# First layer norm moved from the preamble into the step loop, one pair at a time through a single PSUM bank, with start-up loads rearranged

A Trainium2 kernel in raw Bass, reviewed for correctness before it was run.

## The reference

~~~python
import numpy as np
import jax
import jax.numpy as jnp
def _softmax(x, axis=-1):
    return jax.nn.softmax(x, axis=axis)
def _gelu(x):
    return jax.nn.gelu(x, approximate=True)
def _silu(x):
    return jax.nn.silu(x)
def _sigmoid(x):
    return jax.nn.sigmoid(x)
def _layernorm(x, axis=-1, eps=1e-05):
    m = jnp.mean(x, axis=axis, keepdims=True)
    v = jnp.var(x, axis=axis, keepdims=True)
    return (x - m) / jnp.sqrt(v + eps)
def _scatter_add(tgt, idx, src, axis=0):
    return tgt.at[idx].add(src)
def _segment_sum(src, seg, n):
    return jax.ops.segment_sum(src, seg, n)
kernel_name = 'mk_adj_preln_d2_adj_r2_0a3ae3'
def setup_inputs(seed: int=0):
    np.random.seed(seed)
    _w = jnp.asarray
    def _rec_inputs():
        import jax
        import jax.numpy as jnp
        _gk = jax.random.key(seed)
        x = -9.806e-05 + 1 * jax.random.normal(jax.random.fold_in(_gk, 1), (4096, 64), jnp.float32)
        _a = jax.random.bernoulli(jax.random.fold_in(_gk, 2), 0.000976562, (4096, 4096))
        _a = jnp.logical_or(_a, jnp.swapaxes(_a, -1, -2))
        _a = jnp.logical_or(_a, jnp.eye(4096, dtype=bool))
        adj = _a.astype(jnp.int32)
        return (x, adj)
    x, adj = _rec_inputs()
    def _L0_gnn_setup():
        import jax, jax.numpy as jnp
        import numpy as np
        ALPHA = 0.2
        NEG_BIG = -9000000000000000.0
        key = jax.random.key(seed)
        k1, k2, k3, k4, k5 = jax.random.split(key, 5)
        N, M, F_in, F_out = (4096, 4096, 64, 64)
        item_embs = jax.random.normal(k1, (N, F_in), dtype=jnp.float32)
        entity_embs = jax.random.normal(k2, (M, F_in), dtype=jnp.float32)
        adj = jax.random.randint(k3, (N, M), 0, 2, dtype=jnp.int32)
        W = jax.random.normal(k4, (F_in, F_out), dtype=jnp.float32)
        a = jax.random.normal(k5, (2 * F_out, 1), dtype=jnp.float32)
        return {'item_embs': item_embs, 'entity_embs': entity_embs, 'adj': adj, 'W': W, 'a': a}
    _L0_gnn_all = _L0_gnn_setup()
    _L0_gnn_in = {k: v for k, v in _L0_gnn_all.items() if k in ('entity_embs', 'W', 'a')}
    del _L0_gnn_all
    def _L1_gnn_setup():
        import jax, jax.numpy as jnp
        import numpy as np
        N = 8192
        D = 64
        key = jax.random.key(seed)
        kx, ka = jax.random.split(key)
        x = jax.random.normal(kx, (N, D), dtype=jnp.float32)
        adj = jax.random.randint(ka, (N, N), 0, 2, dtype=jnp.int32)
        return {'x': x, 'adj': adj}
    _L1_gnn_all = _L1_gnn_setup()
    _L1_gnn_in = {k: v for k, v in _L1_gnn_all.items() if k in ()}
    del _L1_gnn_all
    return {'x': x, 'adj': adj, 'L0_gnn_entity_embs': _L0_gnn_in['entity_embs'], 'L0_gnn_W': _L0_gnn_in['W'], 'L0_gnn_a': _L0_gnn_in['a']}
def reference(x, adj, L0_gnn_entity_embs, L0_gnn_W, L0_gnn_a):
    import jax
    import jax.numpy as jnp
    def _L0_gnn_ref(item_embs, entity_embs, adj, W, a):
        import jax, jax.numpy as jnp
        import numpy as np
        ALPHA = 0.2
        NEG_BIG = -9000000000000000.0
        F_out = W.shape[1]
        Wh = item_embs @ W
        We = entity_embs @ W
        a1 = a[:F_out, 0]
        a2 = a[F_out:, 0]
        scores = (Wh @ a1)[:, None] + (We @ a2)[None, :]
        e = jnp.where(scores > 0, scores, ALPHA * scores)
        e = jnp.where(adj > 0, e, NEG_BIG)
        attention = jax.nn.softmax(e, axis=1)
        entity_emb_weighted = attention @ entity_embs
        h_prime = entity_emb_weighted + item_embs
        return jax.nn.elu(h_prime)
    def _L1_gnn_ref(x, adj):
        import jax, jax.numpy as jnp
        import numpy as np
        N = 8192
        D = 64
        a = (adj == 1).astype(x.dtype)
        return jnp.matmul(a, x) + x
    h = jnp.maximum(_layernorm(x, axis=-1), 0.0)
    x = x + _L0_gnn_ref(h, L0_gnn_entity_embs, adj, L0_gnn_W, L0_gnn_a)
    h = jnp.maximum(_layernorm(x, axis=-1), 0.0)
    x = x + _L1_gnn_ref(h, adj)
    return x
_drawn_inputs = setup_inputs
def setup_inputs(seed=0):
    import zlib
    import numpy as np
    out = dict(_drawn_inputs(seed))
    spreads = {}
    factors = {}
    for name, (base, spread) in spreads.items():
        noise = np.random.default_rng([zlib.crc32(name.encode()), seed]).standard_normal(out[name].shape)
        drawn = base * np.exp(spread * noise) if base else spread * noise
        out[name] = jnp.asarray(drawn.astype(out[name].dtype))
    for name, factor in factors.items():
        out[name] = (out[name] * factor).astype(out[name].dtype)
    return out
~~~

## The kernel before

This version passed the check below.

Parts that the change does not touch are left out, as marked.

~~~python
from contextlib import ExitStack
import concourse.bass as bass
from concourse import mybir
P = 128
F32 = mybir.dt.float32
BF16 = mybir.dt.bfloat16
FP8 = mybir.dt.float8e4
I32 = mybir.dt.int32
U16 = mybir.dt.uint16
ALU = mybir.AluOpType
ACT = mybir.ActivationFunctionType
X = mybir.AxisListType.X
ALPHA = 0.2
EPS = 1e-5
HALF = 512
SUB = HALF // P
HALVES = (1, 1, 2, 2, 2)
CHUNK = 2048
RING = 23
YS = 4
KC = 32
STEPS = 18
SHIFT = 13
BASE = 6
ROUND = 1.5 * 2.0 ** 23
FLOOR = 16.0
ORDER = ((0, 0), (0, 1), (1, 0), (1, 1), (2, 0), (2, 1), (3, 0), (3, 1),
# ... lines 28 to 30 left out
PIECE_AT = (78, 82, 87, 91, 96, 100, 105, 109, 114, 118, 123, 127, 131, 135, 140, 144, 149, 154)
PIECES = len(PIECE_AT)
VISITS = (1, 3, 5, 7)
OPENS = (0, 2, 4, 6, 8, 10, 12, 14)
PART_AT = (116, 120, 150)
EDGES = 4
RINGED = 16
def graph_layers(nc, adj_t, xt, ent, w_t, a_cols, eye, out, N, M, D):
    NB = len(HALVES)
    NH = N // HALF
    NP = NH // 2
    NT = M // P
    IT = N // P
    NQ = NT // 4
    first = [sum(HALVES[:b]) for b in range(NB + 1)]
    chunk0 = [f * NQ for f in first]
    NC = chunk0[NB]
    STEPS_ALL = NB * NT
# ... lines 49 to 54 left out
    def step_of(p):
        b = block_of(p)
        return b * NT + (p - chunk0[b]) * tiles(b)
    def step_past(p):
        return step_of(p) + tiles(block_of(p))
    def landed_at(q):
        n = max(0, int((q - 8) * 2.2) - 3) if q < 32 else 0
        return max(n, step_past(q - RING) + 5) if q >= RING else n
    def sum_at(b, k):
        n = landed_at(chunk0[b] + (k + 1) * HALVES[b] - 1) + 1
        return max(n, read_at(b - 1) + 2) if b >= 2 else n
    def read_at(b):
        return sum_at(b, NQ - 1) + 1
    SROWS = [(8,), (14, 18), (13, 15), (13, 15)]
    TURN = [max(read_at(b + 1) - b * NT + d, SROWS[b][-1] + 3) for b, d in ((0, 2), (1, 2), (2, 1), (3, 1))]
    LARGEST = [t + 2 for t in TURN]
    SHIFTS = [t + 3 for t in TURN]
    VROWS = [SHIFTS[0] + 2, SHIFTS[1] + 1, SHIFTS[2] + 1, SHIFTS[3] + 1]
    FIN = [dict(den=1, inv=2, bc=3, t=5, e=6, c=8, xc=9, sq=10, var=11, vs=12, h=15, hi=16, r=18, mid=19, lo=21)]
    FIN += [dict(den=1, inv=2, bc=3, t=4, e=4, c=6, xc=7, sq=7, var=8, vs=9, h=11, hi=11, r=12, mid=12, lo=14)
            ] * (NB - 2)
    LONE_AT = 6
    ctx = ExitStack()
    with ctx:
        def sb(name, shape, dt):
            return ctx.enter_context(nc.sbuf_tensor(name, shape, dt))
        def ps(name, shape, dt=F32):
            return ctx.enter_context(nc.psum_tensor(name, shape, dt))
        def sem(name):
            return ctx.enter_context(nc.semaphore(name))
        am = sb("am", [P, RING, CHUNK], BF16)
        edge = sb("edge", [P, EDGES, 2 * CHUNK], FP8)
        part = sb("part", [P, NP, HALF], F32)
        yp = sb("yp", [P, YS, 2 * HALF], F32)
        s8b = sb("s8b", [P, 2, 2 * HALF], F32)
        vx = sb("vx", [P, 2, 2 * HALF], BF16)
        gmax = sb("gmax", [P, 2 * HALF], F32)
        xs = sb("xs", [P, NP, HALF], F32)
        h0 = sb("h0", [P, NP, HALF], F32)
        enta = sb("enta", [P, NT, D + 1], F32)
        h3 = sb("h3", [P, IT, 3 * D], BF16)
# ... lines 96 to 242 left out
        def lanes(b):
            return slice(first[b] % 2 * D, first[b] % 2 * D + HALVES[b] * D)
        def pair(b):
            return first[b] // 2
        def natural(b):
            at = slice(first[b] * SUB, first[b + 1] * SUB)
            return rs[:, 0:HALVES[b] * SUB * D].rearrange("p (t d) -> p t d", d=D), at
        OWN = [v for v, (p, j) in enumerate(ORDER) if j // 2 == p]
        def own_at(v):
            return PIECE_AT[v] - 2
        block = ctx.enter_context(nc.Block())
        @block.sync
        def _(sp):
            sp.dma_start(enta[:], ent).then_inc(ld_ent, 16)
            sp.dma_start(mats[:], eye).then_inc(ld_eye, 16)
            sp.dma_start(xs[:], xt).then_inc(ld_x, 16)
            for p in range(NP):
                sp.wait_ge(out_ready, p + 1)
                sp.dma_start(out[p], yp[:, p, 0:HALF]).then_inc(out_done, 16)
            sp.wait_ge(out_done, 16 * NP)
        @block.gpsimd
        def _(pool):
            g = nc.gpsimd
            steps = [0]
            def link(ins):
                steps[0] += 1
                ins.then_inc(pool_chain, 1)
                pool.wait_ge(pool_chain, steps[0])
            def load(q):
                if q == 18:
                    pool.wait_ge(m2_ready, 1)
                if q == 22:
                    pool.wait_ge(wrow_ps, 1)
                if q >= RING:
                    pool.wait_ge(y_made, step_past(q - RING))
                pool.dma_start(am[:, q % RING], adj_t[q]).then_inc(landed[q % RING], 16)
            def load_edges(v):
                p, j = ORDER[v]
                if v >= RINGED:
                    pool.wait_ge(y_made, step_past(ring_chunk(v)))
                elif v >= EDGES:
                    pool.wait_ge(piece_done, v - EDGES + 1)
# ... lines 285 to 293 left out
            g.iota(krow[:], [[1, KC]], base=0, channel_multiplier=0,
                   allow_small_or_imprecise_dtypes=True).then_inc(consts, 1)
            for k in range(P // KC):
                link(g.iota(wk[k * KC:(k + 1) * KC], [[0, 1]], base=1, channel_multiplier=1,
                            allow_small_or_imprecise_dtypes=True))
            g.tensor_scalar(wk[:], wk[:], float(STEPS), 0.0, ALU.mult, ALU.add).then_inc(consts, 1)
            g.memset(onesf[:], 1.0).then_inc(consts, 1)
            g.memset(onesb[:], 1.0).then_inc(consts, 1)
            g.memset(unit[:], 1.0).then_inc(consts, 1)
# ... lines 303 to 307 left out
            for q in range(4):
                load(q)
            pool.wait_ge(w1_sb, 1)
            g.tensor_tensor(w8[:], onesf[:], w1c[:].to_broadcast([P, P]), ALU.mult).then_inc(w8_ready, 1)
            pool.wait_ge(ld_eye, 16)
            link(g.tensor_tensor(w8s[:], w1c[:].to_broadcast([P, 2]), mean2, ALU.mult))
            g.tensor_scalar(w8s[:], w8s[:], float(D), 0.0, ALU.mult, ALU.add).then_inc(w8_ready, 1)
            def spread_out(p):
                pool.wait_ge(var0_sb, p + 1)
                link(g.tensor_scalar(rstd0[:, p], rstd0[:, p], 1.0, EPS, ALU.mult, ALU.add))
                link(g.tensor_tensor(rstd0[:, p], rstd0[:, p], mhalf[:], ALU.pow))
                g.tensor_tensor(yp[:, p].rearrange("p (t k) -> p t k", k=P),
                                eyef.unsqueeze(1).to_broadcast([P, 2 * SUB, P]),
                                rstd0[:, p].unsqueeze(2).to_broadcast([P, 2 * SUB, P]), ALU.mult).then_inc(sd_ready, 1)
            for q in range(4, 8):
                load(q)
            for p in range(NP):
                spread_out(p)
                for q in range(8 + 2 * p, 10 + 2 * p):
                    load(q)
            pool.wait_ge(esum_sb, 1)
            def third(k, dst):
                return g.tensor_tensor(dst, esp[:, 0], eyef[:, k:k + 1].to_broadcast([P, D + 1]), ALU.mult)
            w = 2 * (D + 1)
            link(g.tensor_tensor(ta[:, 0:w], ta[:, 0:w], ta[:, w:2 * w], ALU.add))
            link(g.tensor_tensor(esum[:, 0], ta[:, 0:D + 1], ta[:, D + 1:w], ALU.add))
# ... lines 334 to 343 left out
            def deviations(b):
                pool.wait_ge(var_sb, b + 1)
                link(g.tensor_scalar(rstd[:], rstd[:], 1.0, EPS, ALU.mult, ALU.add))
                g.tensor_tensor(rstd[:], rstd[:], mhalf[:], ALU.pow).then_inc(rstd_ready, 1)
            def own(w):
                p, j = ORDER[w]
                at = j % 2 * HALF
                pool.wait_ge(eyeb_ready, 1)
                pool.wait_ge(edges_in[w], 32 if p == 0 else 16)
                for i in range(SUB):
                    e = edges(w)[:, i, at + i * P:at + (i + 1) * P]
                    g.tensor_tensor(e, e, eyeb[:], ALU.add, saturate=False).then_inc(own_ready, 1)
            def edges_at(v):
                if v >= RINGED:
                    return max(116 + 3 * (v - RINGED), step_past(ring_chunk(v)))
                return PIECE_AT[v - EDGES] + 5 if v >= EDGES else PIECE_AT[v] - 16
            q, v = 16, 0
            for n in range(STEPS_ALL):
                b, jt = n // NT, n % NT
                while q < NC and (q < RING or step_past(q - RING) <= n):
                    load(q)
                    q += 1
                while v < len(ORDER) and edges_at(v) <= n:
                    load_edges(v)
                    v += 1
                if b >= 1 and jt == FIN[b - 1]["vs"] + 1:
                    deviations(b - 1)
                for w in OWN:
                    if w < PIECES and n == own_at(w):
                        own(w)
            for w in range(v, len(ORDER)):
# ... lines 375 to 377 left out
            deviations(NB - 1)
            for w in OWN[6:]:
                own(w)
        @block.scalar
        def _(act):
            sc = nc.scalar
            act.dma_start(wt_sb[:], w_t).then_inc(ld_w, 16)
            act.dma_start(a_sb[:], a_cols).then_inc(ld_w, 16)
            act.wait_ge(wrow_ps, 1)
            sc.copy(wrow[:], turned[:, 0:D]).then_inc(wrow_sb, 1)
            sc.activation(w1c[:], turned[:, D:D + 1], ACT.Copy, scale=1 - ALPHA).then_inc(w1_sb, 1)
            act.wait_ge(ld_eye, 16)
            sc.copy(eyeb[:], eyef).then_inc(eyeb_ready, 1)
            def s_rows(b, h):
                i = h - first[b]
                act.wait_ge(srow_ps, h + 1)
                if b >= 2 and i == 0:
                    act.wait_ge(y_made, (b - 1) * NT)
                sc.copy(s8b[:, b % 2, i * HALF:(i + 1) * HALF], bank_s(b, i)).then_inc(s8_ready, 1)
            def v_rows(b, h):
                i = h - first[b]
                act.wait_ge(vrow_ps, h + 1)
                if b >= 2 and i == 0:
                    act.wait_ge(am_ready, chunk0[b - 1])
                    act.wait_ge(lone_ready, b - 1)
                sc.copy(vx[:, b % 2, i * HALF:(i + 1) * HALF], bank_s(b, i)).then_inc(vx_ready, 1)
            def sums_out(b):
                act.wait_ge(pv_done, (b + 1) * NT)
                if b >= 1:
                    act.wait_ge(inv_ps, b)
                    act.wait_ge(a_ready, b)
                else:
                    act.wait_ge(zeroed, 1)
                for h in range(first[b], first[b + 1]):
                    s = h % 2
                    sc.copy(rows[D + s * 32:D + s * 32 + 1], acc(h)[D:D + 1, :]).then_inc(den_sb, 1)
                for h in range(first[b], first[b + 1]):
                    s = h % 2
                    sc.copy(num[s * D:(s + 1) * D], acc(h)[0:D, :]).then_inc(num_sb, 1)
            def negatives(b):
                act.wait_ge(a_ready, b + 1)
                sc.activation(tm[:], ta[:], ACT.Relu, scale=-1.0).then_inc(neg_ready, 1)
                act.wait_ge(neg_ready, b + 1)
                sc.activation(tm[:], tm[:], ACT.Exp, scale=-1.0).then_inc(expm_ready, 1)
            def squares(b):
                act.wait_ge(xc_ps, b + 1)
                sc.activation(tm[:], turned, ACT.Square).then_inc(sq_ready, 1)
                sc.activation(ta[:], turned, ACT.Relu).then_inc(relu_ready, 1)
            def variances(b):
                act.wait_ge(var_ps, b + 1)
                if b >= 1:
                    act.wait_ge(hh_ready, b)
                sc.copy(rstd[:], rowp[:, 0:2 * SUB]).then_inc(var_sb, 1)
            def highs(b):
                hh, at = natural(b)
                act.wait_ge(hh_ready, b + 1)
                sc.copy(h3[:, at, 0:D], hh).then_inc(hi_ready, 1)
            def middles(b):
                hh, at = natural(b)
                act.wait_ge(rest_ready, b + 1)
                sc.copy(h3[:, at, D:2 * D], hh).then_inc(mid_ready, 1)
            def move_out(k):
                act.wait_ge(piece_done, VISITS[k] + 1)
                sc.copy(part[:, k], pb[:, 3]).then_inc(part_ready, 1)
            for p in range(NP):
                act.wait_ge(x0_ps, p + 1)
                sc.activation(yp[:, p, 0:HALF], pb[:, p], ACT.Square).then_inc(x0_sq, 1)
                sc.activation(h0[:, p], pb[:, p], ACT.Relu).then_inc(x0_relu, 1)
                act.wait_ge(var0_ps, p + 1)
                sc.copy(rstd0[:, p].rearrange("p (s c) -> p c s", s=2),
                        rowp[:, p * 2 * SUB:(p + 1) * 2 * SUB].rearrange("p (c s) -> p c s", s=2)
                        ).then_inc(var0_sb, 1)
            def s_cols(pairs, src):
                sc.copy(s8c[:, pairs.start * 2 * SUB:pairs.stop * 2 * SUB].rearrange("p (u s c) -> p u c s", s=2, c=SUB),
                        src.rearrange("p (u c s) -> p u c s", c=SUB, s=2)).then_inc(s_col, 1)
            act.wait_ge(esum_ps, 1)
            sc.copy(ta[:, 0:4 * (D + 1)], pa[:, 1, 0:4 * (D + 1)]).then_inc(esum_sb, 1)
            s_rows(0, 0)
            act.wait_ge(s8c_ps, 1)
            s_cols(slice(0, 1), pb[:, 0, 0:2 * SUB])
            v_rows(0, 0)
            act.wait_ge(tb_ready, 1)
            for n in range(STEPS_ALL):
                b, jt = n // NT, n % NT
                act.wait_ge(y_made, n + 1)
                y = yp[:, n % YS, 0:width(b)]
                sc.activation(y, y, ACT.Exp, bias=tbias[:, jt:jt + 1]).then_inc(exp_done, 1)
                if n == 3:
                    act.wait_ge(s8c_ps, 2)
                    s_cols(slice(1, NP), pb[:, 3, 0:(NP - 1) * 2 * SUB])
                if b >= 1:
                    f = FIN[b - 1]
                    if jt == f["den"]:
                        sums_out(b - 1)
                    if jt == f["e"]:
                        negatives(b - 1)
# ... lines 474 to 479 left out
                    if jt == f["mid"]:
                        middles(b - 1)
                for k, v in enumerate(VISITS):
                    if n == PIECE_AT[v] + 5:
                        move_out(k)
                if b + 1 < NB:
                    for i, h in enumerate(range(first[b + 1], first[b + 2])):
                        if jt == SROWS[b][i] + 1:
                            s_rows(b + 1, h)
# ... lines 489 to 497 left out
        def _(dve):
# ... lines 499 to 501 left out
                steps[0] += 1
                ins.then_inc(dve_chain, 1)
                dve.wait_ge(dve_chain, steps[0])
            def normed(p):
                dve.wait_ge(rstd0_ps, p + 1)
                dve.wait_ge(x0_relu, p + 1)
                v.tensor_tensor(h0[:, p], h0[:, p], pb[:, p], ALU.mult).then_inc(h0_ready, 1)
            dve.wait_ge(ld_w, 32)
            v.tensor_copy(arep, a_sb[:, 1:2].to_broadcast([D, P])).then_inc(arep_ready, 1)
            dve.wait_ge(wrow_sb, 1)
            dve.wait_ge(ld_ent, 16)
            link(v.tensor_tensor(prod, enta[:, :, 0:D], wrow[:].unsqueeze(1).to_broadcast([P, NT, D]), ALU.mult))
            link(v.tensor_reduce(tcol[:], prod, X, ALU.add))
            v.tensor_reduce(m2[:, 0:1], tcol[:], X, ALU.max)
            link(v.tensor_reduce(m2[:, 2:3], tcol[:], X, ALU.min))
            v.tensor_scalar(m2[:, 1:2], m2[:, 2:3], -1.0, None, ALU.mult).then_inc(m2_ready, 1)
            v.tensor_scalar(t8neg[:], tcol[:], ALPHA - 1.0, None, ALU.mult)
            dve.wait_ge(m2t_ps, 1)
            link(v.tensor_reduce(r2[:], turned[0:2, 2 * P:3 * P], X, ALU.max))
            v.tensor_scalar(d2[:], eyef[0:2, 0:2], r2[:], None, ALU.mult).then_inc(d2_ready, 1)
            dve.wait_ge(lim_ps, 1)
            link(v.tensor_copy(lim[:, 0:2], turned[:, 3 * P:3 * P + 2]))
# ... lines 524 to 538 left out
            v.tensor_tensor(gtab[:], gtab[:], pw[:].bitcast(F32).unsqueeze(2).to_broadcast([P, NT, KC]),
                            ALU.mult).then_inc(gtab_ready, 1)
            link(v.tensor_scalar(lim[:, 5:6], lim[:, 2:3], 1.0 / ((KC - 1.0) * STEPS), None, ALU.mult))
            link(v.tensor_scalar(lim[:, 6:7], lim[:, 5:6], -1.5 * STEPS + 0.5 - BASE / SHIFT + 0.05, None, ALU.mult))
# ... lines 543 to 546 left out
            def read_sums(b):
                W = width(b)
                sums = pa[:, 0:HALVES[b]].rearrange("p k i -> p (k i)").bitcast(I32)
                dve.wait_ge(g_done, (b + 1) * NQ)
                if b >= 1:
                    dve.wait_ge(gt_ps, first[b])
                link(v.tensor_scalar(gmax[:, 0:W], sums, wk[:], None, ALU.min))
                v.scalar_tensor_tensor(out=gmax[:, 0:W], in0=sums, scalar=2.0 ** -23 / SHIFT, in1=gmax[:, 0:W],
                                       op0=ALU.mult, op1=ALU.add).then_inc(gmax_ready, 1)
            def largest(b, h):
                i = h - first[b]
                dve.wait_ge(gt_ps, h + 1)
                v.tensor_reduce(um[:, i * SUB:(i + 1) * SUB], bank_t(b, i).rearrange("p (c k) -> p c k", k=P),
                                X, ALU.max).then_inc(um_ready, 1)
            def shifts(b):
                s = HALVES[b] * SUB
                dve.wait_ge(um_ready, first[b + 1])
                dve.wait_ge(s_col, 1 if b <= 1 else 2)
                v.tensor_scalar(vq[:, 3, 0:s], um[:, 0:s], STEPS / 2.0, -3e38, ALU.is_ge, ALU.mult)
                link(v.tensor_scalar(vq[:, 0, 0:s], um[:, 0:s], lim[:, 5:6], lim[:, 7:8], ALU.mult, ALU.add))
                link(v.tensor_tensor(vq[:, 1, 0:s], vq[:, 0, 0:s], s8c[:, first[b] * SUB:first[b + 1] * SUB], ALU.add))
                link(v.scalar_tensor_tensor(out=vq[:, 2, 0:s], in0=vq[:, 0, 0:s], scalar=ALPHA, in1=vq[:, 1, 0:s],
                                            op0=ALU.mult, op1=ALU.max))
                link(v.tensor_scalar(vb[:, 0, 0:s], vq[:, 2, 0:s], -1.0, lim[:, 9:10], ALU.mult, ALU.subtract))
                link(v.scalar_tensor_tensor(out=vb[:, 1, 0:s], in0=vq[:, 3, 0:s], scalar=-8.0, in1=vb[:, 0, 0:s],
                                            op0=ALU.add, op1=ALU.max))
# ... lines 573 to 576 left out
                v.tensor_tensor(vd[:, 0:s], eyeb[:].unsqueeze(1).to_broadcast([P, s, P]),
                                vb[:, 2, 0:s].unsqueeze(2).to_broadcast([P, s, P]), ALU.mult).then_inc(vd_ready, 1)
            def put_shift(b, c):
                q = chunk0[b] + c
# ... lines 581 to 598 left out
            def weighted(b):
# ... lines 600 to 603 left out
                link(v.tensor_tensor(ta[:], num[:], turned, ALU.mult))
                v.tensor_tensor(ta[:], ta[:], h0[:, pair(b)], ALU.add).then_inc(a_ready, 1)
            def rows_on(b):
                p, r = pair(b), lanes(b)
                dve.wait_ge(expm_ready, b + 1)
                link(v.scalar_tensor_tensor(out=ta[:], in0=ta[:], scalar=0.0, in1=tm[:], op0=ALU.max, op1=ALU.add))
                v.tensor_tensor(xs[r, p], ta[r], xs[r, p], ALU.add).then_inc(c_ready, 1)
            def normed_again(b):
                m = HALVES[b]
# ... lines 613 to 616 left out
                v.tensor_tensor(hh.rearrange("p (s c) d -> p c s d", s=m),
                                turned.rearrange("p (c s d) -> p c s d", c=SUB, d=D)[:, :, s:s + m],
                                rstd[:].rearrange("p (c s) -> p c s", s=2)[:, :, s:s + m].unsqueeze(3).to_broadcast(
                                    [P, SUB, m, D]), ALU.mult).then_inc(hh_ready, 1)
            def rests(b):
                hh, at = natural(b)
                dve.wait_ge(hi_ready, b + 1)
                v.tensor_tensor(hh, hh, h3[:, at, 0:D], ALU.subtract).then_inc(rest_ready, 1)
            def lasts(b):
                hh, at = natural(b)
                dve.wait_ge(mid_ready, b + 1)
                v.tensor_tensor(h3[:, at, 2 * D:3 * D], hh, h3[:, at, D:2 * D], ALU.subtract).then_inc(h_ready, 1)
            def add_part(k):
                p = ORDER[VISITS[k]][0]
                dve.wait_ge(part_ready, k + 1)
                dve.wait_ge(xc_ps, unit_of(2 * p + 1))
                return v.tensor_tensor(xs[:, p], xs[:, p], part[:, k], ALU.add)
            normed(0)
            normed(1)
            normed(2)
            dve.wait_ge(eyeb_ready, 1)
            read_sums(0)
            largest(0, 0)
            shifts(0)
            normed(3)
            put_shift(0, 0)
            lone_rows(0)
            for n in range(STEPS_ALL):
                b, jt = n // NT, n % NT
                W = width(b)
                T = tiles(b)
# ... lines 648 to 652 left out
                if n >= YS:
                    dve.wait_ge(pv_done, n - YS + 1)
                v.scalar_tensor_tensor(out=yp[:, n % YS, 0:W], in0=s8b[:, b % 2, 0:W], scalar=t8neg[:, jt:jt + 1],
                                       in1=am[:, (chunk0[b] + c) % RING, jt % T * W:(jt % T + 1) * W],
                                       op0=ALU.max, op1=ALU.add).then_inc(y_made, 1)
                if jt % T == T // 2 - 1 and c + 1 < HALVES[b] * NQ:
                    put_shift(b, c + 1)
                if b >= 1:
                    f = FIN[b - 1]
                    if jt == f["inv"]:
                        inverses(b - 1)
                    if jt == f["t"]:
                        weighted(b - 1)
                    if jt == f["c"]:
# ... lines 667 to 671 left out
                    if jt == f["lo"]:
                        lasts(b - 1)
                for k, at in enumerate(PART_AT):
                    if n == at:
                        add_part(k)
                if b + 1 < NB:
# ... lines 678 to 693 left out
            link(add_part(len(PART_AT)))
            for p in range(NP):
                dve.wait_ge(piece_done, 26 + 2 * p)
                v.scalar_tensor_tensor(out=yp[:, p, 0:HALF], in0=gather(24 + 2 * p), scalar=-1.0, in1=xs[:, p],
                                       op0=ALU.add, op1=ALU.add).then_inc(out_ready, 1)
        @block.tensor
        def _(pe):
            t = nc.tensor
            pe.wait_ge(arep_ready, 1)
            t.matmul(turned[:, 0:D], arep, wt_sb[:, 0:D], start=True, stop=True)
            t.matmul(turned[:, D:D + 1], wt_sb[:], a_sb[:, 0:1], start=True, stop=True).then_inc(wrow_ps, 1)
            def variance(p):
                pe.wait_ge(x0_sq, p + 1)
                if p >= 1:
                    pe.wait_ge(var0_sb, p)
                for c in range(SUB):
                    at = (p * SUB + c) * 2
                    mm = t.matmul(rowp[:, at:at + 2], yp[:, p, c * P:(c + 1) * P], mean2, start=True, stop=True)
                mm.then_inc(var0_ps, 1)
            def deviation(p):
                pe.wait_ge(sd_ready, p + 1)
                pe.wait_ge(x0_relu, p + 1)
                for s in range(2):
                    mm = t.matmul(pb[s * D:(s + 1) * D, p], onesf[:, 0:D], yp[:, p, s * HALF:(s + 1) * HALF],
                                  start=True, stop=True, tile_position=(0, s * D))
                mm.then_inc(rstd0_ps, 1)
            def s_rows(b, h):
                i = h - first[b]
                pe.wait_ge(h0_ready, h // 2 + 1)
                pe.wait_ge(w8_ready, 2)
                if b == 0:
                    pe.wait_ge(var0_sb, NP)
                if b >= 1:
                    pe.wait_ge(vx_ready, first[b])
                    pe.wait_ge(s8_ready, first[b])
                if b >= 2:
                    if i == 0:
                        pe.wait_ge(var_sb, b - 1)
                    else:
                        pe.wait_ge(hh_ready, b - 1)
                s = h % 2 * D
                t.matmul(bank_s(b, i), w8[s:s + D], h0[s:s + D, h // 2], start=True, stop=True).then_inc(srow_ps, 1)
            def s_cols(pairs, dst):
                for k, p in enumerate(pairs):
                    for c in range(SUB):
                        at = (k * SUB + c) * 2
                        mm = t.matmul(dst[:, at:at + 2], h0[:, p, c * P:(c + 1) * P], w8s[:], start=True, stop=True)
                mm.then_inc(s8c_ps, 1)
            def biggest(b, k):
                m, T, W = HALVES[b], tiles(b), width(b)
                for q in range(chunk0[b] + k * m, chunk0[b] + (k + 1) * m):
                    pe.wait_ge(landed[q % RING], 16 * (q // RING + 1))
                if b >= 1 and k == 0:
                    pe.wait_ge(gmax_ready, b)
                if b == 2 and k == 0:
                    pe.wait_ge(esum_sb, 1)
                for i in range(m):
                    for g in range(4):
                        jt = 4 * k + g
                        at = jt % T * W + i * HALF
                        mm = t.matmul(pa[g * KC:(g + 1) * KC, i], gtab[:, jt],
                                      am[:, (chunk0[b] + jt // T) % RING, at:at + HALF],
                                      start=(k == 0), stop=(k == NQ - 1), tile_position=(0, g * KC))
                mm.then_inc(g_done, 1)
            def turn(b, h):
                i = h - first[b]
# ... lines 760 to 763 left out
                for c in range(SUB):
                    mm = t.transpose(bank_t(b, i)[:, c * P:(c + 1) * P],
                                     gmax[:, i * HALF + c * P:i * HALF + (c + 1) * P], eyef)
                mm.then_inc(gt_ps, 1)
            def v_rows(b, h):
                i = h - first[b]
                pe.wait_ge(vd_ready, b + 1)
                pe.wait_ge(um_ready, first[b + 1])
                t.matmul(bank_s(b, i), onesb[:], vd[:, i * SUB:(i + 1) * SUB].rearrange("p c k -> p (c k)"),
                         start=True, stop=True).then_inc(vrow_ps, 1)
            def lone_rows(b, h):
                i = h - first[b]
# ... lines 776 to 778 left out
            def spread(b):
# ... lines 780 to 782 left out
                else:
                    pe.wait_ge(hh_ready, b)
                t.matmul(turned, pick[D:P], inv, start=True, stop=True).then_inc(inv_ps, 1)
            def centred(b):
                pe.wait_ge(c_ready, b + 1)
                t.matmul(turned, centre, xs[:, pair(b)], start=True, stop=True).then_inc(xc_ps, 1)
            def variance_again(b):
                pe.wait_ge(sq_ready, b + 1)
                pe.wait_ge(relu_ready, b + 1)
                for c in range(SUB):
                    mm = t.matmul(rowp[:, 2 * c:2 * c + 2], tm[:, c * P:(c + 1) * P], mean2, start=True, stop=True)
                mm.then_inc(var_ps, 1)
                for c in range(SUB):
                    mm = t.transpose(turned[:, c * P:(c + 1) * P], ta[:, c * P:(c + 1) * P], eyef)
                mm.then_inc(hn_ps, 1)
            def neighbours(v, i):
                p, j = ORDER[v]
                jt = j * SUB + i
                if i == 0:
                    pe.wait_ge(edges_in[v], 32 if p == 0 else 16)
                    pe.wait_ge(h_ready, unit_of(j))
                    if v in OWN:
                        pe.wait_ge(own_ready, (OWN.index(v) + 1) * SUB)
                    if v == 0:
                        pe.wait_ge(s_col, 2)
                    elif v - 1 in VISITS:
                        pe.wait_ge(part_ready, VISITS.index(v - 1) + 1)
                    if v == 10:
                        pe.wait_ge(gmax_ready, NB)
                    if v == 14:
                        pe.wait_ge(num_sb, first[NB - 2] + 2)
                for k in range(3):
                    for s in range(2):
                        mm = t.matmul(gather(v)[s * D:(s + 1) * D, :], h3[:, jt, k * D:(k + 1) * D],
                                      edges(v)[:, i, s * HALF:(s + 1) * HALF],
                                      start=(v in OPENS and i == 0 and k == 0),
                                      stop=((v in VISITS or j == NH - 1) and i == SUB - 1 and k == 2),
                                      tile_position=(0, s * D))
                if i == SUB - 1:
                    mm.then_inc(piece_done, 1)
            pe.wait_ge(ld_eye, 16)
            pe.wait_ge(ld_x, 16)
            for p in range(NP):
                t.matmul(pb[:, p], centre, xs[:, p], start=True, stop=True).then_inc(x0_ps, 1)
            variance(0)
            pe.wait_ge(wrow_sb, 1)
            pe.wait_ge(w1_sb, 1)
            pe.wait_ge(m2_ready, 1)
            t.transpose(turned[0:2, 2 * P:3 * P], m2[:, 0:2], eyef).then_inc(m2t_ps, 1)
            pe.wait_ge(d2_ready, 1)
            pe.wait_ge(consts, 6)
            t.matmul(turned[:, 3 * P:3 * P + 2], onesf[0:2, :], d2[:], start=True, stop=True).then_inc(lim_ps, 1)
            for p in range(1, NP):
                variance(p)
            pe.wait_ge(ld_ent, 16)
            w = 4 * (D + 1)
            for k in range(NT // 4):
                mm = t.matmul(pa[:, 1, 0:w], onesf[:], enta[:, 4 * k:4 * k + 4].rearrange("p t d -> p (t d)"),
                              start=(k == 0), stop=(k == NT // 4 - 1))
            mm.then_inc(esum_ps, 1)
            deviation(0)
            pe.wait_ge(gtab_ready, 1)
            for k in range(3):
                biggest(0, k)
            deviation(1)
            s_rows(0, 0)
            pe.wait_ge(h0_ready, 1)
            s_cols((0,), pb[:, 0])
            biggest(0, 3)
            biggest(0, 4)
            deviation(2)
            biggest(0, 5)
            biggest(0, 6)
            deviation(3)
            biggest(0, 7)
            turn(0, 0)
            v_rows(0, 0)
            pe.wait_ge(h0_ready, NP)
            s_cols(range(1, NP), pb[:, 3])
            for n in range(STEPS_ALL):
                b, jt = n // NT, n % NT
                for b2 in range(1, NB):
                    for k in range(NQ):
                        if sum_at(b2, k) == n:
                            biggest(b2, k)
                if b >= 1:
                    f = FIN[b - 1]
                    if jt == f["bc"]:
                        spread(b - 1)
                    if jt == f["xc"]:
                        centred(b - 1)
                    if jt == f["var"]:
                        variance_again(b - 1)
                if b + 1 < NB:
                    for i, h in enumerate(range(first[b + 1], first[b + 2])):
                        if jt == SROWS[b][i]:
                            s_rows(b + 1, h)
                        if jt == TURN[b]:
                            turn(b + 1, h)
                        if jt == VROWS[b]:
                            v_rows(b + 1, h)
                pe.wait_ge(exp_done, n + 1)
                for h in range(first[b], first[b + 1]):
                    i = h - first[b]
                    if jt == 0 and h >= 3:
                        pe.wait_ge(num_sb, h - 2)
                    mm = t.matmul(acc(h)[0:D + 1, :], enta[:, jt], yp[:, n % YS, i * HALF:(i + 1) * HALF],
                                  start=(jt == 0), stop=(jt == NT - 1))
                mm.then_inc(pv_done, 1)
                if jt == LONE_AT:
                    for h in range(first[b], first[b + 1]):
# ... lines 894 to 907 left out
def kernel(x, adj, L0_gnn_entity_embs, L0_gnn_W, L0_gnn_a):
# ... lines 909 to 911 left out
    N, D = x.shape
    M = adj.shape[1]
    NT, NP = M // P, N // HALF // 2
# ... lines 915 to 938 left out
    ins = {k: nc.dram_tensor(k, v.shape, mybir.dt.from_np(v.dtype), kind="ExternalInput").ap()
           for k, v in arrays.items()}
    out = nc.dram_tensor("out", (NP, P, HALF), F32, kind="ExternalOutput").ap()
# ... lines 942 to 946 left out
~~~

## The change

The version shortens the start-up by normalising only pair 0 before the step loop and spreading pairs 1 to 3 over later steps through `NORM_AT`. All four pairs take turns in `pb[:, 3]`, with `part` as scratch, so `yp`, `rowp` and the other `pb` banks stay free. The x load is split so that pair 0 can start before the rest lands. The small weight loads move to the sync queue, and the whole 23-slot adjacency ring is requested earlier.

~~~diff
--- before.py
+++ after.py
@@ -73,8 +73,9 @@
     FIN = [dict(den=1, inv=2, bc=3, t=5, e=6, c=8, xc=9, sq=10, var=11, vs=12, h=15, hi=16, r=18, mid=19, lo=21)]
     FIN += [dict(den=1, inv=2, bc=3, t=4, e=4, c=6, xc=7, sq=7, var=8, vs=9, h=11, hi=11, r=12, mid=12, lo=14)
             ] * (NB - 2)
     LONE_AT = 6
+    NORM_AT = {1: 3, 2: 34, 3: 50}
     ctx = ExitStack()
     with ctx:
         def sb(name, shape, dt):
             return ctx.enter_context(nc.sbuf_tensor(name, shape, dt))
@@ -252,11 +253,14 @@
             return PIECE_AT[v] - 2
         block = ctx.enter_context(nc.Block())
         @block.sync
         def _(sp):
+            sp.dma_start(wt_sb[:], w_t).then_inc(ld_w, 16)
+            sp.dma_start(a_sb[:], a_cols).then_inc(ld_w, 16)
             sp.dma_start(enta[:], ent).then_inc(ld_ent, 16)
             sp.dma_start(mats[:], eye).then_inc(ld_eye, 16)
-            sp.dma_start(xs[:], xt).then_inc(ld_x, 16)
+            sp.dma_start(xs[:, 0], xt[:, 0]).then_inc(ld_x, 16)
+            sp.dma_start(xs[:, 1:NP], xt[:, 1:NP]).then_inc(ld_x, 16)
             for p in range(NP):
                 sp.wait_ge(out_ready, p + 1)
                 sp.dma_start(out[p], yp[:, p, 0:HALF]).then_inc(out_done, 16)
             sp.wait_ge(out_done, 16 * NP)
@@ -315,17 +319,16 @@
             def spread_out(p):
                 pool.wait_ge(var0_sb, p + 1)
                 link(g.tensor_scalar(rstd0[:, p], rstd0[:, p], 1.0, EPS, ALU.mult, ALU.add))
                 link(g.tensor_tensor(rstd0[:, p], rstd0[:, p], mhalf[:], ALU.pow))
-                g.tensor_tensor(yp[:, p].rearrange("p (t k) -> p t k", k=P),
+                g.tensor_tensor(part[:, 0:2].rearrange("p h (t k) -> p (h t) k", k=P),
                                 eyef.unsqueeze(1).to_broadcast([P, 2 * SUB, P]),
                                 rstd0[:, p].unsqueeze(2).to_broadcast([P, 2 * SUB, P]), ALU.mult).then_inc(sd_ready, 1)
             for q in range(4, 8):
                 load(q)
-            for p in range(NP):
-                spread_out(p)
-                for q in range(8 + 2 * p, 10 + 2 * p):
-                    load(q)
+            spread_out(0)
+            for q in range(8, RING):
+                load(q)
             pool.wait_ge(esum_sb, 1)
             def third(k, dst):
                 return g.tensor_tensor(dst, esp[:, 0], eyef[:, k:k + 1].to_broadcast([P, D + 1]), ALU.mult)
             w = 2 * (D + 1)
@@ -356,14 +359,17 @@
             def edges_at(v):
                 if v >= RINGED:
                     return max(116 + 3 * (v - RINGED), step_past(ring_chunk(v)))
                 return PIECE_AT[v - EDGES] + 5 if v >= EDGES else PIECE_AT[v] - 16
-            q, v = 16, 0
+            q, v = RING, 0
             for n in range(STEPS_ALL):
                 b, jt = n // NT, n % NT
-                while q < NC and (q < RING or step_past(q - RING) <= n):
+                while q < NC and step_past(q - RING) <= n:
                     load(q)
                     q += 1
+                for p, at in NORM_AT.items():
+                    if n == at + 3:
+                        spread_out(p)
                 while v < len(ORDER) and edges_at(v) <= n:
                     load_edges(v)
                     v += 1
                 if b >= 1 and jt == FIN[b - 1]["vs"] + 1:
@@ -380,10 +386,8 @@
                 own(w)
         @block.scalar
         def _(act):
             sc = nc.scalar
-            act.dma_start(wt_sb[:], w_t).then_inc(ld_w, 16)
-            act.dma_start(a_sb[:], a_cols).then_inc(ld_w, 16)
             act.wait_ge(wrow_ps, 1)
             sc.copy(wrow[:], turned[:, 0:D]).then_inc(wrow_sb, 1)
             sc.activation(w1c[:], turned[:, D:D + 1], ACT.Copy, scale=1 - ALPHA).then_inc(w1_sb, 1)
             act.wait_ge(ld_eye, 16)
@@ -438,34 +442,40 @@
                 sc.copy(h3[:, at, D:2 * D], hh).then_inc(mid_ready, 1)
             def move_out(k):
                 act.wait_ge(piece_done, VISITS[k] + 1)
                 sc.copy(part[:, k], pb[:, 3]).then_inc(part_ready, 1)
-            for p in range(NP):
+            def norm_squares(p):
                 act.wait_ge(x0_ps, p + 1)
-                sc.activation(yp[:, p, 0:HALF], pb[:, p], ACT.Square).then_inc(x0_sq, 1)
-                sc.activation(h0[:, p], pb[:, p], ACT.Relu).then_inc(x0_relu, 1)
+                sc.activation(part[:, 2], pb[:, 3], ACT.Square).then_inc(x0_sq, 1)
+                sc.activation(h0[:, p], pb[:, 3], ACT.Relu).then_inc(x0_relu, 1)
+            def norm_variances(p):
                 act.wait_ge(var0_ps, p + 1)
                 sc.copy(rstd0[:, p].rearrange("p (s c) -> p c s", s=2),
-                        rowp[:, p * 2 * SUB:(p + 1) * 2 * SUB].rearrange("p (c s) -> p c s", s=2)
-                        ).then_inc(var0_sb, 1)
-            def s_cols(pairs, src):
-                sc.copy(s8c[:, pairs.start * 2 * SUB:pairs.stop * 2 * SUB].rearrange("p (u s c) -> p u c s", s=2, c=SUB),
-                        src.rearrange("p (u c s) -> p u c s", c=SUB, s=2)).then_inc(s_col, 1)
+                        pb[:, 3, 0:2 * SUB].rearrange("p (c s) -> p c s", s=2)).then_inc(var0_sb, 1)
+            def s_cols(p):
+                act.wait_ge(s8c_ps, p + 1)
+                sc.copy(s8c[:, p * 2 * SUB:(p + 1) * 2 * SUB].rearrange("p (s c) -> p c s", s=2),
+                        pb[:, 3, 0:2 * SUB].rearrange("p (c s) -> p c s", s=2)).then_inc(s_col, 1)
+            norm_squares(0)
+            norm_variances(0)
             act.wait_ge(esum_ps, 1)
             sc.copy(ta[:, 0:4 * (D + 1)], pa[:, 1, 0:4 * (D + 1)]).then_inc(esum_sb, 1)
             s_rows(0, 0)
-            act.wait_ge(s8c_ps, 1)
-            s_cols(slice(0, 1), pb[:, 0, 0:2 * SUB])
+            s_cols(0)
             v_rows(0, 0)
             act.wait_ge(tb_ready, 1)
             for n in range(STEPS_ALL):
                 b, jt = n // NT, n % NT
                 act.wait_ge(y_made, n + 1)
                 y = yp[:, n % YS, 0:width(b)]
                 sc.activation(y, y, ACT.Exp, bias=tbias[:, jt:jt + 1]).then_inc(exp_done, 1)
-                if n == 3:
-                    act.wait_ge(s8c_ps, 2)
-                    s_cols(slice(1, NP), pb[:, 3, 0:(NP - 1) * 2 * SUB])
+                for p, at in NORM_AT.items():
+                    if n == at:
+                        norm_squares(p)
+                    if n == at + 2:
+                        norm_variances(p)
+                    if n == at + 14:
+                        s_cols(p)
                 if b >= 1:
                     f = FIN[b - 1]
                     if jt == f["den"]:
                         sums_out(b - 1)
@@ -504,9 +514,9 @@
                 dve.wait_ge(dve_chain, steps[0])
             def normed(p):
                 dve.wait_ge(rstd0_ps, p + 1)
                 dve.wait_ge(x0_relu, p + 1)
-                v.tensor_tensor(h0[:, p], h0[:, p], pb[:, p], ALU.mult).then_inc(h0_ready, 1)
+                v.tensor_tensor(h0[:, p], h0[:, p], pb[:, 3], ALU.mult).then_inc(h0_ready, 1)
             dve.wait_ge(ld_w, 32)
             v.tensor_copy(arep, a_sb[:, 1:2].to_broadcast([D, P])).then_inc(arep_ready, 1)
             dve.wait_ge(wrow_sb, 1)
             dve.wait_ge(ld_ent, 16)
@@ -560,9 +570,9 @@
                                 X, ALU.max).then_inc(um_ready, 1)
             def shifts(b):
                 s = HALVES[b] * SUB
                 dve.wait_ge(um_ready, first[b + 1])
-                dve.wait_ge(s_col, 1 if b <= 1 else 2)
+                dve.wait_ge(s_col, pair(b) + 1)
                 v.tensor_scalar(vq[:, 3, 0:s], um[:, 0:s], STEPS / 2.0, -3e38, ALU.is_ge, ALU.mult)
                 link(v.tensor_scalar(vq[:, 0, 0:s], um[:, 0:s], lim[:, 5:6], lim[:, 7:8], ALU.mult, ALU.add))
                 link(v.tensor_tensor(vq[:, 1, 0:s], vq[:, 0, 0:s], s8c[:, first[b] * SUB:first[b + 1] * SUB], ALU.add))
                 link(v.scalar_tensor_tensor(out=vq[:, 2, 0:s], in0=vq[:, 0, 0:s], scalar=ALPHA, in1=vq[:, 1, 0:s],
@@ -631,15 +641,12 @@
                 dve.wait_ge(part_ready, k + 1)
                 dve.wait_ge(xc_ps, unit_of(2 * p + 1))
                 return v.tensor_tensor(xs[:, p], xs[:, p], part[:, k], ALU.add)
             normed(0)
-            normed(1)
-            normed(2)
             dve.wait_ge(eyeb_ready, 1)
             read_sums(0)
             largest(0, 0)
             shifts(0)
-            normed(3)
             put_shift(0, 0)
             lone_rows(0)
             for n in range(STEPS_ALL):
                 b, jt = n // NT, n % NT
@@ -656,8 +663,11 @@
                                        in1=am[:, (chunk0[b] + c) % RING, jt % T * W:(jt % T + 1) * W],
                                        op0=ALU.max, op1=ALU.add).then_inc(y_made, 1)
                 if jt % T == T // 2 - 1 and c + 1 < HALVES[b] * NQ:
                     put_shift(b, c + 1)
+                for p, at in NORM_AT.items():
+                    if n == at + 12:
+                        normed(p)
                 if b >= 1:
                     f = FIN[b - 1]
                     if jt == f["inv"]:
                         inverses(b - 1)
@@ -701,29 +711,29 @@
             t = nc.tensor
             pe.wait_ge(arep_ready, 1)
             t.matmul(turned[:, 0:D], arep, wt_sb[:, 0:D], start=True, stop=True)
             t.matmul(turned[:, D:D + 1], wt_sb[:], a_sb[:, 0:1], start=True, stop=True).then_inc(wrow_ps, 1)
+            def first_centred(p):
+                if p >= 1:
+                    pe.wait_ge(s_col, p)
+                pe.wait_ge(ld_x, 16 if p == 0 else 32)
+                t.matmul(pb[:, 3], centre, xs[:, p], start=True, stop=True).then_inc(x0_ps, 1)
             def variance(p):
                 pe.wait_ge(x0_sq, p + 1)
-                if p >= 1:
-                    pe.wait_ge(var0_sb, p)
+                pe.wait_ge(x0_relu, p + 1)
                 for c in range(SUB):
-                    at = (p * SUB + c) * 2
-                    mm = t.matmul(rowp[:, at:at + 2], yp[:, p, c * P:(c + 1) * P], mean2, start=True, stop=True)
+                    mm = t.matmul(pb[:, 3, 2 * c:2 * c + 2], part[:, 2, c * P:(c + 1) * P], mean2, start=True, stop=True)
                 mm.then_inc(var0_ps, 1)
             def deviation(p):
                 pe.wait_ge(sd_ready, p + 1)
-                pe.wait_ge(x0_relu, p + 1)
                 for s in range(2):
-                    mm = t.matmul(pb[s * D:(s + 1) * D, p], onesf[:, 0:D], yp[:, p, s * HALF:(s + 1) * HALF],
-                                  start=True, stop=True, tile_position=(0, s * D))
+                    mm = t.matmul(pb[s * D:(s + 1) * D, 3], onesf[:, 0:D], part[:, s], start=True, stop=True,
+                                  tile_position=(0, s * D))
                 mm.then_inc(rstd0_ps, 1)
             def s_rows(b, h):
                 i = h - first[b]
                 pe.wait_ge(h0_ready, h // 2 + 1)
                 pe.wait_ge(w8_ready, 2)
-                if b == 0:
-                    pe.wait_ge(var0_sb, NP)
                 if b >= 1:
                     pe.wait_ge(vx_ready, first[b])
                     pe.wait_ge(s8_ready, first[b])
                 if b >= 2:
@@ -732,13 +742,12 @@
                     else:
                         pe.wait_ge(hh_ready, b - 1)
                 s = h % 2 * D
                 t.matmul(bank_s(b, i), w8[s:s + D], h0[s:s + D, h // 2], start=True, stop=True).then_inc(srow_ps, 1)
-            def s_cols(pairs, dst):
-                for k, p in enumerate(pairs):
-                    for c in range(SUB):
-                        at = (k * SUB + c) * 2
-                        mm = t.matmul(dst[:, at:at + 2], h0[:, p, c * P:(c + 1) * P], w8s[:], start=True, stop=True)
+            def s_cols(p):
+                pe.wait_ge(h0_ready, p + 1)
+                for c in range(SUB):
+                    mm = t.matmul(pb[:, 3, 2 * c:2 * c + 2], h0[:, p, c * P:(c + 1) * P], w8s[:], start=True, stop=True)
                 mm.then_inc(s8c_ps, 1)
             def biggest(b, k):
                 m, T, W = HALVES[b], tiles(b), width(b)
                 for q in range(chunk0[b] + k * m, chunk0[b] + (k + 1) * m):
@@ -803,9 +812,9 @@
                     pe.wait_ge(h_ready, unit_of(j))
                     if v in OWN:
                         pe.wait_ge(own_ready, (OWN.index(v) + 1) * SUB)
                     if v == 0:
-                        pe.wait_ge(s_col, 2)
+                        pe.wait_ge(s_col, NP)
                     elif v - 1 in VISITS:
                         pe.wait_ge(part_ready, VISITS.index(v - 1) + 1)
                     if v == 10:
                         pe.wait_ge(gmax_ready, NB)
@@ -820,46 +829,33 @@
                                       tile_position=(0, s * D))
                 if i == SUB - 1:
                     mm.then_inc(piece_done, 1)
             pe.wait_ge(ld_eye, 16)
-            pe.wait_ge(ld_x, 16)
-            for p in range(NP):
-                t.matmul(pb[:, p], centre, xs[:, p], start=True, stop=True).then_inc(x0_ps, 1)
-            variance(0)
+            first_centred(0)
             pe.wait_ge(wrow_sb, 1)
             pe.wait_ge(w1_sb, 1)
             pe.wait_ge(m2_ready, 1)
             t.transpose(turned[0:2, 2 * P:3 * P], m2[:, 0:2], eyef).then_inc(m2t_ps, 1)
+            variance(0)
             pe.wait_ge(d2_ready, 1)
             pe.wait_ge(consts, 6)
             t.matmul(turned[:, 3 * P:3 * P + 2], onesf[0:2, :], d2[:], start=True, stop=True).then_inc(lim_ps, 1)
-            for p in range(1, NP):
-                variance(p)
             pe.wait_ge(ld_ent, 16)
             w = 4 * (D + 1)
             for k in range(NT // 4):
                 mm = t.matmul(pa[:, 1, 0:w], onesf[:], enta[:, 4 * k:4 * k + 4].rearrange("p t d -> p (t d)"),
                               start=(k == 0), stop=(k == NT // 4 - 1))
             mm.then_inc(esum_ps, 1)
             deviation(0)
             pe.wait_ge(gtab_ready, 1)
-            for k in range(3):
+            for k in range(4):
                 biggest(0, k)
-            deviation(1)
             s_rows(0, 0)
-            pe.wait_ge(h0_ready, 1)
-            s_cols((0,), pb[:, 0])
-            biggest(0, 3)
-            biggest(0, 4)
-            deviation(2)
-            biggest(0, 5)
-            biggest(0, 6)
-            deviation(3)
-            biggest(0, 7)
+            s_cols(0)
+            for k in range(4, NQ):
+                biggest(0, k)
             turn(0, 0)
             v_rows(0, 0)
-            pe.wait_ge(h0_ready, NP)
-            s_cols(range(1, NP), pb[:, 3])
             for n in range(STEPS_ALL):
                 b, jt = n // NT, n % NT
                 for b2 in range(1, NB):
                     for k in range(NQ):
@@ -872,8 +868,17 @@
                     if jt == f["xc"]:
                         centred(b - 1)
                     if jt == f["var"]:
                         variance_again(b - 1)
+                for p, at in NORM_AT.items():
+                    if n == at:
+                        first_centred(p)
+                    if n == at + 2:
+                        variance(p)
+                    if n == at + 8:
+                        deviation(p)
+                    if n == at + 14:
+                        s_cols(p)
                 if b + 1 < NB:
                     for i, h in enumerate(range(first[b + 1], first[b + 2])):
                         if jt == SROWS[b][i]:
                             s_rows(b + 1, h)
~~~

## The check

The check is the build for the chip, then a run in the instruction-level simulator with its race detector on. The run must end, and the outputs must be finite and agree with the reference within bounds. The ways it can end:

A. it passes
B. a data race: two accesses to the same memory (SBUF, PSUM or DRAM) that nothing orders, a PSUM bank conflict among them
C. a semaphore race: a wait that different increments can meet, or an increment or clear that is not ordered with a wait and can change what the wait sees
D. deadlock or hang: instructions wait on each other for ever, whether the build finds the cycle, the simulator stops, or the run times out
E. NaN or inf turns up in an output or on the way
F. wrong values: finite, but they differ from the reference by more than the check allows
G. a read of memory that was never written or still holds another tile's data, or an access out of bounds
H. the build refuses the kernel: no space, an operand or instruction that the hardware rules do not allow, or a check of the builder such as low-precision accumulation
I. the chip stops the program with an error

## The review, before the run

Sizes: NP = 4, NT = 32, NQ = 8, 160 steps. The pair slots start at steps 3, 34 and 50, and the last `s_cols` is at step 64.

**Input load, least trusted.** The sync queue issues `xs[:, 0]` and then `xs[:, 1:NP]`. Both use `.then_inc(ld_x, 16)`, and no wait separates them. The tensor engine runs `pe.wait_ge(ld_x, 16 if p == 0 else 32)`.

The value 32 needs both transfers, so it is sound. The value 16 can be met by the first transfer, by the second, or by a mix of their partial increments. The Trainium skill's DMA page says a DMA's 16 increments come from engines that finish independently, that completion is not FIFO per issuing engine, and that each in-flight buffer needs its own semaphore. Nothing but issue order makes the first 16 belong to `xs[:, 0]`.

Every other visible DMA wait is unambiguous:
- `ld_w` is waited at its total of 32.
- `edges_in[v]` is waited at its total.
- `out_done` is waited at 64.
- `landed` has one semaphore per ring slot, and a slot is refilled only after `y_made`.

The early wait on `ld_x` is the only one of its kind. Only a checker that treats one queue as ordered would let it pass.

**`pb[:, 3]`.** One chain covers each pair:
- `first_centred` writes the bank, and ACT reads it twice. `variance` waits on both `x0_sq` and `x0_relu`.
- ACT copies out under `var0_sb`, Pool signals `sd_ready`, and `deviation` writes.
- DVE `normed` reads after `rstd0_ps`. PE `s_cols` waits `h0_ready`, and ACT copies under `s_col`.
- The next `first_centred` waits `s_col, p`.

The first graph piece is at step 78 and waits `s_col, NP` = 4. Accumulators appear to rotate over three other banks (`h >= 3` waits `num_sb, h - 2`). Safe.

**`part`.** ACT rewrites `part[:, 2]` only after its own wait on `var0_ps` for the previous pair. Pool rewrites `part[:, 0:2]` after a `var0_sb` that follows a later `variance`, which follows the previous `deviation` in PE order. `move_out(0)` is at step 87, after ACT's wait on `s8c_ps` = 4. Safe unless an omitted line aliases `part`.

**`rowp` wait.** The removed `var0_sb, NP` guarded early reads of `rowp`. The preamble no longer uses `rowp`, so the removal is consistent.

**Progress.** For pair 1:
- PE centres at step 3, ACT squares at 3, and the variance is at 5.
- Pool spreads at 6, PE deviates at 11, and DVE multiplies at 15.
- PE and ACT take the score columns at 17.

Every wait looks back to an earlier step of another engine, or to the PE part that precedes ACT's part of the same step. Pair 3 centres at 50, and the `s_col` of 3 it needs comes at ACT step 48. Pool's `load(23)` waits `y_made` 4, and `spread_out(1)` waits an ACT copy at step 5. No cycle.

**Consumers.** `h0_ready` of 2, 3 and 4 comes at steps 15, 46 and 62. `s_rows` needs them at 46, 77 and 109. `shifts` waits `pair(b) + 1`, that is 1, 1, 2, 3, 4, which matches the `s8c` columns each block reads.

**Ring loads.** Slots 0–3, 4–7 and 8–22 are issued once, and the loop resumes at 23. The guards for slots 18 and 22 remain in `load`. A hidden scratch alias in slots 16–21 used by Pool is a small risk.

**Layouts.** `"p h (t k) -> p (h t) k"` is contiguous and equals the old `yp` layout. Each `deviation` operand is `part[:, s]`. The `s8c` and `rstd0` reorderings match the old ones for one pair. The dtypes stay fp32 and the arithmetic is unchanged. Each 8-column write into the bank is read as 8 columns, so no unwritten PSUM is read.

Chances: A 0.27, B 0.09, C 0.56, D 0.02, E 0.01, F 0.02, G 0.01, H 0.02, I 0.00.
Forecast: C.

## The result

The version failed with a semaphore race.

~~~text
SemaphoreRace: PE (I-1700) waits for semaphore $103 ld_x >= 16, which can be met by SP (I-56) (incremented it to 16) and also by SP (I-57) (incremented it to 32): on hardware the wait may pass after either.
~~~

## The repair

A later version passed the same check. Against the failing version:

~~~diff
--- before.py
+++ after.py
@@ -163,18 +163,19 @@
             return pb[:, 3] if v <= VISITS[-1] else (pb[:, 3], pa[:, 0], pa[:, 1], pb[:, 2])[p]
         def bank_s(b, i):
             return (rowp, turned)[i]
         def bank_t(b, i):
             return (turned, rowp)[i]
         ld_w = sem("ld_w")
         ld_eye = sem("ld_eye")
         ld_ent = sem("ld_ent")
         ld_x = sem("ld_x")
+        ld_xs = sem("ld_xs")
         landed = [sem(f"landed{k}") for k in range(RING)]
         edges_in = [sem(f"edges_in{v}") for v in range(len(ORDER))]
         out_done = sem("out_done")
         consts = sem("consts")
         zeroed = sem("zeroed")
         eyeb_ready = sem("eyeb_ready")
         dve_chain = sem("dve_chain")
         pool_chain = sem("pool_chain")
         arep_ready = sem("arep_ready")
@@ -253,19 +254,19 @@
             return PIECE_AT[v] - 2
         block = ctx.enter_context(nc.Block())
         @block.sync
         def _(sp):
             sp.dma_start(wt_sb[:], w_t).then_inc(ld_w, 16)
             sp.dma_start(a_sb[:], a_cols).then_inc(ld_w, 16)
             sp.dma_start(enta[:], ent).then_inc(ld_ent, 16)
             sp.dma_start(mats[:], eye).then_inc(ld_eye, 16)
             sp.dma_start(xs[:, 0], xt[:, 0]).then_inc(ld_x, 16)
-            sp.dma_start(xs[:, 1:NP], xt[:, 1:NP]).then_inc(ld_x, 16)
+            sp.dma_start(xs[:, 1:NP], xt[:, 1:NP]).then_inc(ld_xs, 16)
             for p in range(NP):
                 sp.wait_ge(out_ready, p + 1)
                 sp.dma_start(out[p], yp[:, p, 0:HALF]).then_inc(out_done, 16)
             sp.wait_ge(out_done, 16 * NP)
         @block.gpsimd
         def _(pool):
             g = nc.gpsimd
             steps = [0]
             def link(ins):
@@ -709,19 +710,19 @@
         @block.tensor
         def _(pe):
             t = nc.tensor
             pe.wait_ge(arep_ready, 1)
             t.matmul(turned[:, 0:D], arep, wt_sb[:, 0:D], start=True, stop=True)
             t.matmul(turned[:, D:D + 1], wt_sb[:], a_sb[:, 0:1], start=True, stop=True).then_inc(wrow_ps, 1)
             def first_centred(p):
                 if p >= 1:
                     pe.wait_ge(s_col, p)
-                pe.wait_ge(ld_x, 16 if p == 0 else 32)
+                pe.wait_ge(ld_x if p == 0 else ld_xs, 16)
                 t.matmul(pb[:, 3], centre, xs[:, p], start=True, stop=True).then_inc(x0_ps, 1)
             def variance(p):
                 pe.wait_ge(x0_sq, p + 1)
                 pe.wait_ge(x0_relu, p + 1)
                 for c in range(SUB):
                     mm = t.matmul(pb[:, 3, 2 * c:2 * c + 2], part[:, 2, c * P:(c + 1) * P], mean2, start=True, stop=True)
                 mm.then_inc(var0_ps, 1)
             def deviation(p):
                 pe.wait_ge(sd_ready, p + 1)
~~~

## Which parts matter

Each of these was run through the same check:

- only the part of the repair at lines 172 to 172 (from `landed = [sem(f"landed{k}") for k in range(RING)]`) of the failing version: failed with a semaphore race, as before
- the repair without its part at lines 262 to 262 (from `sp.dma_start(xs[:, 1:NP], xt[:, 1:NP]).then_inc(ld_x, 16)`) of the failing version: failed with a semaphore race, as before
- the repair without its part at lines 718 to 718 (from `pe.wait_ge(ld_x, 16 if p == 0 else 32)`) of the failing version: deadlocked ("DeadlockException: Deadlock detected! / simulate(): machine quiescent with 41 timeline(s) still parked — deadlock: /   core 0 I-1001: parked on DeviceAcquire { device: Engine { engine: DVE, component: WAIT_STAGE }, role: OTHER, parts: DeviceParts { mask: 65535, mode: 0 } }")

## Why

**The fault.** The change splits one input load into two, and both halves count on one semaphore:

`sp.dma_start(xs[:, 0], xt[:, 0]).then_inc(ld_x, 16)`
`sp.dma_start(xs[:, 1:NP], xt[:, 1:NP]).then_inc(ld_x, 16)`

The sync engine issues them one after the other with no wait between, so both can be in flight together. The tensor engine then runs `pe.wait_ge(ld_x, 16 if p == 0 else 32)` in `first_centred`.

The only wait for 16 on `ld_x` in the code shown is the one in `first_centred(0)`, so that is I-1700 in the message. The two increments are I-56, counted to 16, and I-57, counted to 32. The wait is meant to say that `xs[:, 0]` has landed. A count of 16 does not say that: the second transfer alone reaches it, and so does a mix of partial increments from both. The matmul behind the wait reads `xs[:, 0]`.

The version before had one load, `sp.dma_start(xs[:], xt)`, and one wait for 16. There 16 was the total, so only that load could meet it. The wait for 32 in the failing version has the same property, because 32 is the total of both loads. The message names only the wait for 16.

**The repair.** It has three parts, and all three work together:

- `ld_xs = sem("ld_xs")` supplies a second semaphore. Alone it failed with a semaphore race as before, since nothing used it.
- `.then_inc(ld_xs, 16)` on the second load leaves `ld_x` with a single source. The repair without this part failed with a semaphore race as before. This is the line that removes the race on the wait for 16.
- `pe.wait_ge(ld_x if p == 0 else ld_xs, 16)` makes the later pairs wait for the load they read. Without it the run deadlocked.

**The deadlock without the last part.** `ld_x` then ends at 16. In the tensor engine's order, `first_centred(1)` at step 3 stands before that step's `exp_done` wait and its matmuls into `acc`. It waits for 32, and the sync engine has no further increment of `ld_x` to give.

The scalar engine, at step 3 after its Exp, waits in `norm_squares(1)` for the second `x0_ps`, which that tensor engine matmul would give. The vector engine can go on until step 7 at the latest. There it waits for `pv_done` 4, and only steps 0 to 2 have given theirs.

This chain is read from the code. The message printed names only a parked DVE wait stage among 41 timelines, and does not name `ld_x`.

**Cure or silence.** The repair is a cure. `ld_x` and `ld_xs` now have one load each and are waited at their full 16, so the wait says which bytes are present.

The repair leaves the rest of the change as it was: the shared bank `pb[:, 3]`, the scratch in `part`, the `NORM_AT` steps, the earlier ring loads and the move of the weight loads. The repaired version passed, so none of these is behind the failure. The two `ld_w` loads also share a semaphore, but the vector engine waits for their total of 32.

**Not settled.** Waiting for 32 at pair 0 too would also make the count a total, at the price of the early start. That was not run.

## On a chip

It could do harm on a chip: the Trainium skill's DMA page says that completion is not first-in first-out per issuing engine, and that with two DMAs in flight on one semaphore the later one's early engine completions can fill the count, which was observed on trn2 as stale reads. Here the centring matmul of pair 0 could then read parts of `xs[:, 0]` before they land. No run on a chip is shown for this kernel.

## The review in hindsight

The review was right, and the deciding step was to ask which increments can make up the value 16: "The value 16 can be met by the first transfer, by the second, or by a mix of their partial increments." It also separated this wait from the sound ones by comparing waits with the total on their semaphore, as with `ld_w` at 32, and for `landed` by the refill that comes only after `y_made`.

One side remark is inexact. The review says "The preamble no longer uses `rowp`", but `bank_s` returns `(rowp, turned)[i]`, so `s_rows(0, 0)` and `v_rows(0, 0)` still write `rowp` there. That definition stood among the lines left out and is seen only in the repair's context. The conclusion holds all the same: the removed `var0_sb` wait guarded the old variance results in `rowp`, and those now go to `pb[:, 3]`.

## What to carry to other kernels

When one load is split so that work can start on its first part, give each part its own semaphore. A wait below the total of several DMAs in flight on one semaphore does not say which of them has landed, even when one engine issues them in order. Where loads in flight together share a semaphore, check that every wait on it is for the full total. When an increment moves to a new semaphore, move every wait that counted it, or the old count may never be reached.
